# A change to a kernel

A Trainium2 kernel in raw Bass. Each change is traced through the code before it is run; then its result is given, and at the end why.

## The inputs

From the reference program:

~~~python
kernel_name = 'mk_flamingo_gated_d2_seqx_r4_202a75'
~~~

The reference program's inputs, by name, type and shape:

~~~text
x: float32 [4, 512, 256]
ctx_1024: float32 [4, 512, 256]
g_xattn: float32 [2]
g_ffn: float32 [2]
L0_xattn_Wq: float32 [256, 256]
L0_xattn_Wk: float32 [256, 256]
L0_xattn_Wv: float32 [256, 256]
L0_xattn_Wo: float32 [256, 256]
L0_ffn_w1s: float32 [256, 1024]
L0_ffn_w2s: float32 [256, 1024]
L0_ffn_w3s: float32 [1024, 256]
L0_ffn_W1: float32 [8, 256, 1024]
L0_ffn_W2: float32 [8, 256, 1024]
L0_ffn_W3: float32 [8, 1024, 256]
L0_ffn_Wg: float32 [256, 8]
L1_xattn_Wk: float32 [256, 256]
L1_xattn_Wv: float32 [256, 256]
L1_xattn_bv: float32 [256]
L1_xattn_Wq: float32 [256, 256]
L1_xattn_bq: float32 [256]
L1_xattn_Wo: float32 [256, 256]
L1_xattn_bo: float32 [256]
L1_ffn_W_exp: float32 [256, 1024]
L1_ffn_b_exp: float32 [1024]
L1_ffn_up_weights: float32 [10, 512, 2, 2]
L1_ffn_up_bias: float32 [1024]
L1_ffn_down_weights: float32 [10, 512, 2, 2]
L1_ffn_W_con: float32 [1024, 256]
L1_ffn_b_con: float32 [256]
L1_ffn_down_bias: float32 [256]
~~~

## The kernel

This version passes the check below. Parts that the changes do not touch are left out, as marked.

~~~python
from contextlib import ExitStack
import numpy as np
import concourse.bass as bass
from concourse import mybir
F32 = mybir.dt.float32
F32R = mybir.dt.float32r
I32 = mybir.dt.int32
U32 = mybir.dt.uint32
ALU = mybir.AluOpType
ACT = mybir.ActivationFunctionType
AX = mybir.AxisListType
P = 128
B, L, D = 4, 512, 256
T = B * L // P
TB = L // P
KD = D // P
NH = 16
DK = D // NH
F = 1024
KF = F // P
NE = 8
NT = T + NE - 1
# ... lines 23 to 26 left out
UNITS = T // 2
# ... lines 28 to 33 left out
def build(nc, x, ctxT, gates, wq0, wkv0, wo0, wg, wexp, wk1, wv1, wq1, wo1, bo1,
          weT, uplow, dnlow, high, cols, wc, bc, db, out):
    with ExitStack() as ctx:
# ... lines 37 to 40 left out
        def f32r(v):
            t = v.tensor
            if t.name not in twins:
                twins[t.name] = nc.alloc_sbuf_tensor_at(t.name + "_r", list(t.shape), F32R, offset=start[t.name])
            return bass.AP(tensor=twins[t.name], offset=v.offset, ap=[list(a) for a in v.ap])
# ... lines 46 to 50 left out
        ys = nc.dram_tensor("expert_rows", (NT * P, D), F32).ap()
# ... lines 52 to 54 left out
        WQ0 = sb("WQ0", [P, KD, D])
# ... lines 56 to 68 left out
        IDENT = sb("IDENT", [P, P])
# ... lines 70 to 72 left out
        GATE = sb("GATE", [P, 4])
        TG = sb("TG", [P, 4])
        IOTA8 = sb("IOTA8", [P, NE])
        IOTAM = sb("IOTAM", [P, T])
        IOTAT = sb("IOTAT", [1, NT])
        IOTAI = sb("IOTAI", [P, NE + T + NT], I32)
        IOTAX = sb("IOTAX", [P, P + 1 + NT + 1 + T], I32)
        IOTAF = sb("IOTAF", [P, P + 1 + NT + 1 + T])
        ROWNUM = IOTAF[:, 0:P]
        PARTNUM = IOTAF[:, P:P + 1]
        TILETOP = IOTAF[:, P + 1:P + 2 + NT]
        TILENUM = IOTAF[:, P + 2 + NT:P + 2 + NT + T]
        PRODQ = sb("PRODQ", [P, DK * DK * NH])
        PRODV = sb("PRODV", [P, DK * DK * NH])
        SHARED = sb("SHARED", [P, 2 * F])
        CTX = SHARED[:, 0:2 * KD * P].rearrange("p (r k t) -> p r k t", r=2, k=KD)
        PR = SHARED[:, 2 * KD * P:2 * KD * P + 2 * D].rearrange("p (r d) -> p r d", r=2)
        KV = SHARED[:, 2 * KD * P + 2 * D:2 * F].rearrange("p (r d) -> p r d", r=2)
        XN = sb("XN", [P, D])
        XH = sb("XH", [P, 2, D])
        XT = sb("XT", [P, KD, P])
# ... lines 94 to 113 left out
        INV = sb("INV", [P, NT], U32)
        SUMI = sb("SUMI", [P, NT])
        EI = sb("EI", [1, NT])
        GE = sb("GE", [1, NT, NE])
        SUM2 = sb("SUM2", [1, SLOTS, NT])
        TAB = sb("TAB", [1, 1 + SLOTS, NT], I32)
# ... lines 120 to 124 left out
        HB = SHARED[:, :].rearrange("p (r f) -> p r f", r=2)
# ... lines 126 to 138 left out
        PLACE = x2[:, after_rt:after_rt + T * 2 * NT].rearrange("p (t n) -> p t n", t=T)
        after_place = after_rt + T * 2 * NT
        TOPS = x2[:, after_place:after_place + T * (NT + 1)].rearrange("p (t n) -> p t n", t=T)
        HERE = flatV[:, KF * D:KF * D + T * P].rearrange("p (t m) -> p t m", t=T)
        TMPZ = EB[:, 1, :].rearrange("p (a d) -> p a d", a=4)
        WET = sb("WET", [P, KF, W1P])
        CTXB = [WET[:, :, :].rearrange("p c d -> p (c d)")[:, r * KD * L:(r + 1) * KD * L]
# ... lines 146 to 148 left out
        TMP = TMPH[:, :, :].rearrange("p a b -> p (a b)")
        BH = sb("BH", [P, KF])
        sf = SLOT[:, :, :].rearrange("p s w -> p (s w)")
        at = [0]
        def part(n):
            at[0] += n
            return sf[:, at[0] - n:at[0]]
# ... lines 156 to 162 stand in the diff
        H4 = part(KF * U).rearrange("p (c t) -> p c t", c=KF)
        TO = part(D)
        TY = part(D)
        CTXL1 = part(KD * L).rearrange("p (k t) -> p k t", k=KD)
        YG = part(TB * D).rearrange("p (t d) -> p t d", t=TB)
# ... lines 168 to 174 stand in the diff
        WVO = [WV1[:, k, :] for k in range(KD)]
        WVOL = [WO1[:, k, :] for k in range(KD)]
        BVB = HA[:, 0:KD, :]
        BVO = BIAS[:, 0, :]
        WEFFL = [G[:, :], HA[:, :, :].rearrange("p k t -> p (k t)")]
        MDNL = x2[:, 0:KF * D].rearrange("p (c d) -> p c d", c=KF)
        HF = [v.rearrange("p r d -> p (r d)") for v in (XS[:, :, :], XST[:, :, :, :].rearrange("p r k t -> p r (k t)"))]
# ... lines 182 to 186 left out
        STC = sb("STC", [P, TB, 6])
        MVC = sb("MVC", [P, TB, 2])
        VE = sb("VE", [P, TB])
        RS = sb("RS", [P, TB])
        BCD = sb("BCD", [P, D])
        PB = [ctx.enter_context(nc.psum_tensor(f"bank{i}", [P, 512], F32)) for i in range(8)]
        SCP = PB[0][:, 0:D]
        AOP = PB[0][:, D:2 * D]
        w_in = sem("w_in")
        wg_in = sem("wg_in")
# ... lines 197 to 207 left out
        tanh_s = sem("tanh_s")
        names = """qk_prod scores rowmax shifted exp_done sums a_ready av_read ln1_stats ln1_agg ln1_eps
        ln1_rstd xn_ready ln2_stats ln2_agg ln2_eps ln2_rstd xn2_ready x1_ready xT_done xT_sb q_done
# ... lines 211 to 222 left out
        slot_uses = sem("slot_uses")
# ... lines 224 to 239 left out
        ctx_split = sem("ctx_split")
# ... lines 241 to 244 left out
        ctx_in = [sem("ctx_in0"), sem("ctx_in1")]
# ... lines 246 to 250 left out
        d_xT_sb v_high q_high ctx_high fold_high sc_done nmax nmax_s p_done pT_done pT_hi pT_sb av_done rinv av_out x3_ready
# ... lines 252 to 254 left out
        ring_free = [sem(f"ring_free{i}") for i in range(3)]
# ... lines 256 to 279 left out
        def sweep_b(step):
            for t in range(NT + 2):
                step(lambda n: ((t - n) // 2, (t - n) % 2) if 0 <= t - n < NT else None)
        def num(jp):
            return 2 * jp[0] + jp[1]
        def tile(n):
            return n // 2, n % 2
# ... lines 287 to 299 stand in the diff
                if u and u < UNITS:
                    uses.append(("down", u - 1, 0))
            return {use: n for n, use in enumerate(uses)}
        RING = [PB[n] for n in (4, 6, 7)]
        RING_AT = ring_order()
        def ring(*use):
            n = RING_AT[use]
# ... lines 307 to 310 left out
            return bank[:, :].rearrange("p (q k t) -> p q k t", q=2, k=KD)
        def high_pair(n, bit, q):
            c0 = ((q >> bit) << (bit + 1)) | (q & ((1 << bit) - 1))
            cf = [HIC[:, n, bit, q, i:i + 1] for i in range(4)]
            if n:
                cf[1], cf[2] = cf[2], cf[1]
            return c0, c0 | (1 << bit), cf
# ... lines 318 to 324 stand in the diff
                t = 2 * j + par
                if not (isinstance(j, int) and j == 0):
                    sp.wait_ge(tile_in[par], 32 * j)
                    sp.wait_ge(s["kv_done"], t - 1)
                sp.dma_start(X[:, t, :], x[bass.ds(t * P, P), :]).then_inc(tile_in[par], 16)
                sp.dma_start(CTX[:, par, :, :],
# ... lines 331 to 333 left out
            for w, src in ((WQ0, wq0), (WKV0, wkv0)):
                sp.dma_start(w[:, :, :], src.rearrange("(k p) n -> p k n", p=P)).then_inc(w_in, 16)
            load_tile(0, 1)
            for w, src in ((WO0, wo0), (WG, wg)):
                sp.dma_start(w[:, :, :], src.rearrange("(k p) n -> p k n", p=P)).then_inc(wg_in, 16)
            sp.dma_start(GATE[:, :], gates.partition_broadcast(P)).then_inc(wg_in, 16)
# ... lines 340 to 371 left out
            for n in range(SLOTS, NE):
                base = sp.value_load(BASEI[0:1, n - 2:n - 1], min_val=1, max_val=NT + 1)
                sp.wait_ge(slot_uses, base)
                sp.dma_start(SLOT[:, n % SLOTS, :], wexp[n]).then_inc(slot_in[n % SLOTS], 16)
            sp.wait_ge(rt_ps, KF)
            def load_ctx(b):
                if b >= 2:
                    sp.wait_ge(c["sc_done"], TB * (b - 1))
                sp.dma_start(CTXB[b % 2], ctxT[:, b * L:(b + 1) * L].rearrange("(k p) t -> p k t", p=P))\
                    .then_inc(ctx_in[b % 2], 16)
            def outputs(b):
                for q in range(TB):
                    tile = b * TB + q
# ... lines 385 to 395 left out
        def _(gp):
            gp.memset(IDENT[:, :], 0.0).then_inc(consts, 1)
# ... lines 398 to 401 left out
            gp.affine_select(out=IDENT[:, :], in_=IDENT[:, :], compare_op=ALU.not_equal, fill=1.0,
# ... lines 403 to 408 left out
            gp.iota(IOTAI[:, NE + T:], pattern=[[1, NT]], base=0, channel_multiplier=0).then_inc(iotas, 1)
            gp.iota(IOTAX[:, 0:P], pattern=[[1, P]], base=0, channel_multiplier=0).then_inc(iotas, 1)
            gp.iota(IOTAX[:, P:P + 1], pattern=[[0, 1]], base=0, channel_multiplier=1).then_inc(iotas, 1)
            gp.iota(IOTAX[:, P + 1:P + 2 + NT], pattern=[[P, NT + 1]], base=0, channel_multiplier=0).then_inc(iotas, 1)
            gp.iota(IOTAX[:, P + 2 + NT:], pattern=[[1, T]], base=0, channel_multiplier=0).then_inc(iotas, 1)
# ... lines 414 to 443 left out
            def step(of):
                if (t3 := of(3)) is not None:
                    second_root(num(t3))
                if (t0 := of(0)) is not None:
# ... lines 448 to 450 left out
                    if first(t0, 1):
                        grown_up()
                    elif first(t0, 2):
                        value_bias()
                if (t1 := of(1)) is not None:
# ... lines 456 to 458 left out
                    for hf in range(2):
                        if not first(t1, 1):
# ... lines 461 to 493 left out
            def high(n, m, width, stage, at):
                for q in range(4):
# ... lines 496 to 502 left out
                    if at + q < NT:
# ... lines 504 to 527 left out
            gp.wait_ge(ys_out, 16 * NT)
            def gather(u):
                if u >= 2:
                    gp.wait_ge(x2_added, u - 1)
                for q in range(2):
                    t = 2 * u + q
                    gp.indirect_dma_start(out=YG[:, t % TB, :], out_offset=None, in_=ys,
# ... lines 535 to 545 left out
            for u in range(UNITS):
                if u + 2 < UNITS:
                    gather(u + 2)
                if u + 2 < UNITS:
# ... lines 550 to 552 left out
        def _(pe):
            def product(dst, lhs, rhs, chunks, signal=None):
                for k in range(chunks):
                    last = pe.matmul(dst, lhs(k), rhs(k), start=(k == 0), stop=(k == chunks - 1))
                if signal is not None:
                    last.then_inc(signal, 1)
            def flip(bank, src, signal, n=KD):
                for k in range(n):
                    last = pe.transpose(bank[:, k * P:(k + 1) * P], src[:, k * P:(k + 1) * P], IDENT[:, :])
                last.then_inc(signal, 1)
            pe.nop().then_inc(slot_uses, 1)
# ... lines 564 to 567 left out
            def up_half(t3, hf):
                n = 2 * num(t3) + hf
                for bank, w, done, free in ((PB[6], W1, "h1_done", "gelu_done"),
                                            (PB[7], W2, "h2_done", "mult_done")):
                    if not (first(t3, 1) and hf == 0):
                        pe.wait_ge(s[free], n)
                    for q in range(4):
                        m = 4 * hf + q
                        product(bank[:, q * P:(q + 1) * P], lambda k: w[:, k, m * P:(m + 1) * P],
                                lambda k: X2T[:, t3[1], k, :], KD, s[done] if q == 3 else None)
            def attended(t3):
                n3 = num(t3)
                pe.wait_ge(s["a_ready"], n3 + 1)
                if first(t3, 1):
                    pe.wait_ge(wg_in, 48)
# ... lines 583 to 585 left out
                flip(PB[3], AO[:, :], s["aT_done"])
            def out_rows(t3):
                n3 = num(t3)
                pe.wait_ge(s["aT_sb"], n3 + 1)
                if not first(t3, 1):
                    pe.wait_ge(s["lg_sb"], n3)
                product(PB[5][:, 0:D], lambda k: AT[:, k, :], lambda k: WO0[:, k, :], KD, s["o_done"])
            def down_rows(t4):
                n4 = num(t4)
                pe.wait_ge(s["mult_done"], 2 * n4 + 2)
                if not first(t4, 1):
                    pe.wait_ge(s["y_added"], n4)
                product(PB[2][:, 0:D], lambda k: HA[:, k, :], lambda k: W3[:, k, :], KF, s["y_done"])
            def normal_rows(t3):
                pe.wait_ge(s["xn2_ready"], num(t3) + 1)
                flip(PB[3], XH[:, t3[1], :], s["x2T_done"])
            def gate(t3):
                pe.wait_ge(s["x2T_sb"], num(t3) + 1)
                product(PB[5][:, 0:NE], lambda k: X2T[:, t3[1], k, :], lambda k: WG[:, k, :], KD, s["gate_done"])
            def step(of):
                t0, t3, t4 = of(0), of(3), of(4)
                if t3 is not None:
                    attended(t3)
# ... lines 609 to 620 stand in the diff
                    if first(t0, 2) and not first(t0, 1):
                        pair_products()
                if t4 is not None:
# ... lines 624 to 643 stand in the diff
                    for m in range(KD):
                        product(bank[:, m * D:(m + 1) * D], lambda k: a[:, k, m * P:(m + 1) * P], lambda k: b[:, k, :],
                                KD, pair_ps if m == KD - 1 else None)
                for m in range(KD):
                    product(PB[2][:, m:m + 1], lambda k: WK1[:, k, m * P:(m + 1) * P], lambda k: BQ[:, k:k + 1], KD,
                            pair_ps if m == KD - 1 else None)
            def fold_up():
                pe.wait_ge(pair_sb, 3)
                pe.wait_ge(bvb_ready, KD)
                product(PB[2][:, 0:D], lambda k: BVB[:, k, :], lambda k: WO1[:, k, :], KD, pair_ps)
                pe.wait_ge(e_up, 1)
                pe.wait_ge(we_in, 16)
                for m in range(KF):
                    if m >= 2:
                        pe.wait_ge(rt_sb, m - 1)
                    product(PB[6 + m % 2][:, 0:W1P], lambda k: GROW[:, 1, m * P:(m + 1) * P],
# ... lines 660 to 674 left out
            def inverse():
                for t in range(T):
                    if t % 8 == 0:
                        pe.wait_ge(here_ok, 3 + t // 8)
                    last = pe.matmul(PB[4][:, 0:2 * NT], f32r(HERE[:, t, :]), f32r(PLACE[:, t, :]),
# ... lines 680 to 708 left out
            def step_b(of):
                t0, t1, t2 = of(0), of(1), of(2)
                if t2 is not None:
                    n2 = num(t2)
                    slot2 = held_for.pop(n2)[0]
                    for r, free in enumerate(("hT_a", "hT_d")):
                        pe.wait_ge(e["b_mult"], 2 * n2 + 1 + r)
                        if not first(t2, 1):
                            pe.wait_ge(e[free], n2)
                        flip(PB[5 + r], HB[:, t2[1], r * 512:(r + 1) * 512], e["hT_done"], 4)
                if t0 is not None:
                    n = num(t0)
                    pe.wait_ge(xs_in[t0[1]], 16 * t0[0] + 16)
                    if not first(t0, 1):
                        pe.wait_ge(e["sT_sb"], n)
                    flip(PB[0], XS[:, t0[1], :], e["sT_done"])
                if t1 is not None:
# ... lines 726 to 730 left out
                    for hf in range(2):
                        for bank, at, done, free in ((PB[1 + hf], 0, "b_h1", "b_gelu"),
                                                     (PB[3 + hf], KD * F, "b_h2", "b_mult")):
                            if not first(t1, 1):
                                pe.wait_ge(e[free], 2 * n + hf - 1)
                            elif hf == 1:
                                pe.wait_ge(s["y_added"], T)
                            product(bank[:, :], lambda k: XST[:, t1[1], k, :],
# ... lines 739 to 741 left out
                if t2 is not None:
                    pe.wait_ge(e["hT_a"], n2 + 1)
                    pe.wait_ge(e["hT_d"], n2 + 1)
                    if not first(t2, 1):
                        pe.wait_ge(e["by_sb"], n2)
                    product(PB[7][:, 0:D], lambda k: HBT[:, k, :],
                            lambda k: SLOT[:, bass.ds(slot2, 1), 2 * KD * F + k * D:
                                           2 * KD * F + (k + 1) * D].rearrange("p o f -> p (o f)"),
                            KF, slot_uses)
                if t0 is not None and num(t0) + 1 < NT:
                    held_for[num(t0) + 1] = placed(num(t0) + 1)
            sweep_b(step_b)
            def fill(use, make):
                bank, k, before = ring(*use)
                if before:
                    pe.wait_ge(ring_free[k], before)
                make(bank, ring_full[k])
            def flips(bank, at, u, ready, signal):
                for q in range(2):
                    pe.wait_ge(c[ready], 2 * u + q + 1)
                    for k in range(KD):
                        last = pe.transpose(bank[:, (KD * q + k) * P:(KD * q + k + 1) * P],
                                            XNC[:, at + q, k * P:(k + 1) * P], IDENT[:, :])
# ... lines 765 to 773 left out
            def queries(u):
                pe.wait_ge(c["c_xT_sb"], u + 1)
                def make(bank, full):
                    for m in range(KD):
                        at = slice(m * P, (m + 1) * P)
                        parts(bank[:, m * U:(m + 1) * U], lambda k: (WQK[k][:, at], WQKL[k][:, at]),
                              lambda k: (XN3T[:, k, :], XN3TL[:, k, :]), KD, full if m == KD - 1 else None)
                fill(("queries", u), make)
            def values(b, r):
                pe.wait_ge(ctx_split, b + 1)
                cx, cl = CTXH[b % 2], CTXB[b % 2]
                def make(bank, full):
                    for h in range(2):
                        at = slice((2 * r + h) * P, (2 * r + h + 1) * P)
                        parts(bank[:, h * D:(h + 1) * D], lambda k: (cx[:, k, at], cl[:, k, at]),
                              lambda k: (WVO[k], WVOL[k]), KD, full if h else None)
                fill(("values", b, r), make)
# ... lines 791 to 798 left out
            def down(d, q):
                pe.wait_ge(c["h_split"], 4 * d + 4)
                if d == 0:
                    for i in range(4):
                        _, k, before = ring("fold", i)
                        pe.wait_ge(ring_free[k], before + 1)
# ... lines 805 to 808 left out
            def scores(n):
                b, at = n // TB, slice(n % 2 * P, (n % 2 + 1) * P)
                if n % 2 == 0:
                    _, k, before = ring("queries", n // 2)
                    pe.wait_ge(ring_free[k], before + 1)
                if n:
                    pe.wait_ge(c["p_done"], n)
                parts(PB[1][:, :], lambda k: (QT[:, k, at], QTL[:, k, at]),
                      lambda k: (CTXH[b % 2][:, k, :], CTXB[b % 2][:, k, :]), KD, c["sc_done"])
            def flip_weights(n):
# ... lines 819 to 821 left out
                flip(PB[2], PS[:, n % 2, :], c["pT_done"], TB)
            def attend(n):
                if n % TB == 0:
                    for r in range(2):
                        _, k, before = ring("values", n // TB, r)
                        pe.wait_ge(ring_free[k], before + 1)
                pe.wait_ge(c["pT_sb"], n + 1)
# ... lines 829 to 835 stand in the diff
                    fold(3)
                if has_down:
                    down(u - 2, 1)
                if has_up:
                    flips(PB[5], 2, u - 1, "d_xn", "d_xT")
                flip_weights(2 * u)
                scores(2 * u + 1)
                if has_up:
                    up(u - 1, 0)
                attend(2 * u)
                if has_up:
                    up(u - 1, 1)
                flip_weights(2 * u + 1)
                if has_next:
                    flips(PB[0], 0, u + 1, "c_xn", "c_xT")
                if has_up:
                    up(u - 1, 2)
                    up(u - 1, 3)
                attend(2 * u + 1)
                if has_values:
                    for r in range(2):
                        values((u + 1) // 2, r)
                if has_next:
                    queries(u + 1)
                if has_up:
                    down(u - 1, 0)
            def last_rows():
                d = UNITS - 1
# ... lines 864 to 886 left out
            def fold_down():
                pe.wait_ge(rt_high, 1)
                pe.wait_ge(e["hT_d"], NT)
                pe.wait_ge(e["by_sb"], NT)
                for n in range(KF):
# ... lines 892 to 894 left out
                    for h in range(2):
                        last = pe.transpose(FOLD[n % 4][:, h * P:(h + 1) * P],
                                            RT[:, m0 + h, k * P:(k + 1) * P], IDENT[:, :])
                    last.then_inc(wm_ps, 1)
            def fold(i):
                def make(bank, full):
                    for h in range(2):
                        m = 2 * i + h
                        product(bank[:, h * D:(h + 1) * D], lambda k: EC[:, m * P:(m + 1) * P],
                                lambda k: Z[:, m, :], 1, full if h else None)
                fill(("fold", i), make)
            pe.wait_ge(c_in, 16 * 5)
            fold_down()
            pe.wait_ge(pair_split, 2)
            values(0, 0)
# ... lines 910 to 915 stand in the diff
            fold(2)
            sweep_cd(unit)
# ... lines 918 to 925 stand in the diff
                if not first(t4, 1):
                    act.wait_ge(s["mult_done"], n - 1)
                act.activation(G[:, hf * 512:(hf + 1) * 512], PB[6][:, :], ACT.Gelu).then_inc(s["gelu_done"], 1)
            def attended(t3):
                act.wait_ge(s["aT_done"], num(t3) + 1)
                act.activation(AT[:, :, :].rearrange("p k t -> p (k t)"), PB[3][:, 0:D], ACT.Copy)\
                    .then_inc(s["aT_sb"], 1)
            def normal_rows(t3):
# ... lines 934 to 939 stand in the diff
            def step(of):
                t0, t1, t3, t4 = of(0), of(1), of(3), of(4)
                if t4 is not None:
                    gelu(t4, 0)
                if t3 is not None:
# ... lines 945 to 950 stand in the diff
                    if not first(t0, 2):
# ... lines 952 to 958 stand in the diff
                    act.wait_ge(s["shifted"], n1 + 1)
                    if not first(t1, 2):
                        act.wait_ge(s["av_prod"], 2 * n1 - 2)
                        act.wait_ge(s["sums"], n1 - 1)
                    act.activation(PR[:, t1[1], :], SC[:, :], ACT.Exp, scale=float(DK) ** -0.5)\
# ... lines 964 to 973 stand in the diff
                    fold_up()
            def pair_products():
                for n, (dst, src) in enumerate(((WQ1[:, :, :].rearrange("p k d -> p (k d)"), PB[6][:, :]),
                                                (WV1[:, :, :].rearrange("p k d -> p (k d)"), PB[7][:, :]),
                                                (BK[:, :], PB[2][:, 0:KD]))):
                    act.wait_ge(pair_ps, n + 1)
                    act.activation(dst, src, ACT.Copy).then_inc(pair_sb, 1)
            def fold_up():
                act.wait_ge(pair_ps, 4)
                act.activation(BVO, PB[2][:, 0:D], ACT.Copy).then_inc(pair_sb, 1)
                for m in range(KF):
                    act.wait_ge(rt_ps, m + 1)
                    act.activation(RT[:, m, :], PB[6 + m % 2][:, 0:W1P], ACT.Copy).then_inc(rt_sb, 1)
# ... lines 987 to 1002 left out
            def step_b(of):
                t0, t1, t2 = of(0), of(1), of(2)
                if t2 is not None:
                    n2 = num(t2)
                    act.wait_ge(e["hT_done"], 2 * n2 + 1)
                    act.activation(HBT[:, 0:4, :].rearrange("p k t -> p (k t)"), PB[5][:, :], ACT.Copy)\
                        .then_inc(e["hT_a"], 1)
                if t0 is not None:
                    n = num(t0)
                    act.wait_ge(e["sT_done"], n + 1)
                    act.activation(XST[:, t0[1], :, :].rearrange("p k t -> p (k t)"), PB[0][:, 0:D], ACT.Copy)\
                        .then_inc(e["sT_sb"], 1)
                if t1 is not None:
                    n = num(t1)
                    for hf in range(2):
                        act.wait_ge(e["b_h1"], 2 * n + hf + 1)
                        if not first(t1, 1):
# ... lines 1020 to 1022 left out
                if t2 is not None:
                    act.wait_ge(slot_uses, n2 + 2)
                    if not first(t2, 1):
                        act.wait_ge(ys_out, 16 * n2)
                    act.activation(YS[:, :], PB[7][:, 0:D], ACT.Copy).then_inc(e["by_sb"], 1)
# ... lines 1028 to 1031 left out
            def copies(bank, u, turned, dst, signal):
                act.wait_ge(c[turned], u + 1)
                act.activation(f32r(pair(dst)), by_row_tile(bank), ACT.Copy).then_inc(c[signal], 1)
            def queries(u):
                bank, k, before = ring("queries", u)
                act.wait_ge(ring_full[k], before + 1)
                for m in range(KD):
                    act.activation(f32r(QT[:, m, :]), bank[:, m * U:(m + 1) * U], ACT.Identity,
                                   bias=BK[:, m:m + 1]).then_inc(c["q_high"], 1)
# ... lines 1041 to 1047 stand in the diff
                n = 4 * d + i
                act.wait_ge(ring_full[k], before + 1)
                if n >= 2:
                    act.wait_ge(c["h_split"], n - 1)
                for h, signal in enumerate((c["h_first"], ring_free[k])):
                    m = 2 * i + h
                    act.activation(HF[i % 2][:, h * U:(h + 1) * U], bank[:, h * U:(h + 1) * U], ACT.Gelu,
                                   bias=BH[:, m:m + 1]).then_inc(signal, 1)
                act.wait_ge(c["h_first"], n + 1)
                act.wait_ge(ring_free[k], before + 1)
                act.activation(f32r(H4[:, 2 * i:2 * i + 2, :].rearrange("p c t -> p (c t)")), HF[i % 2], ACT.Copy)\
# ... lines 1059 to 1067 left out
            def context(b):
                act.wait_ge(ctx_in[b % 2], 16 * (b // 2) + 16)
                act.activation(f32r(CTXH[b % 2].rearrange("p k t -> p (k t)")),
                               CTXB[b % 2].rearrange("p k t -> p (k t)"), ACT.Copy).then_inc(c["ctx_high"], 1)
            def flipped_weights(n):
                act.wait_ge(c["pT_done"], n + 1)
                act.activation(f32r(PT.rearrange("p k t -> p (k t)")), PB[2][:, :], ACT.Copy)\
                    .then_inc(c["pT_hi"], 1)
            def unit(u, has_up, has_down, has_next, has_second, has_values):
                weights(2 * u)
                if u == 0:
                    fold(3)
                if has_up:
                    copies(PB[5], u - 1, "d_xT", XN4T, "d_xT_hi")
                flipped_weights(2 * u)
                weights(2 * u + 1)
                if has_up:
                    hidden(u - 1, 0)
                    hidden(u - 1, 1)
                flipped_weights(2 * u + 1)
                if has_next:
                    copies(PB[0], u + 1, "c_xT", XN3T, "c_xT_hi")
                if has_up:
                    hidden(u - 1, 2)
                    hidden(u - 1, 3)
                if has_values:
                    for r in range(2):
# ... lines 1095 to 1102 stand in the diff
                act.activation(f32r(WEFF[:, k, m0 * P:(m0 + 2) * P]), FOLD[n % 4][:, 0:2 * P], ACT.Copy)\
                    .then_inc(wm_high, 1)
            def fold(i):
                bank, k, before = ring("fold", i)
                act.wait_ge(ring_full[k], before + 1)
                act.activation(f32r(MDN[:, 2 * i:2 * i + 2, :].rearrange("p c d -> p (c d)")), bank[:, :], ACT.Copy)\
                    .then_inc(c["fold_high"], 1)
# ... lines 1110 to 1115 stand in the diff
            fold(2)
            sweep_cd(unit)
            copies(PB[5], UNITS - 1, "d_xT", XN4T, "d_xT_hi")
            for i in range(4):
                hidden(UNITS - 1, i)
        @block.vector
        def _(dve):
# ... lines 1123 to 1126 left out
            def scores(t1):
                n, par = num(t1), t1[1]
                dve.wait_ge(s["q_done"], n + 1)
                dve.wait_ge(s["kv_sb"], n + 1)
                dve.tensor_tensor(
# ... lines 1132 to 1134 left out
                    ALU.mult).then_inc(s["qk_prod"], 1)
            def score_sums(t1):
                dve.wait_ge(s["qk_prod"], num(t1) + 1)
# ... lines 1138 to 1140 left out
            def add_attended(t3):
                n3 = num(t3)
                dve.wait_ge(s["o_done"], n3 + 1)
                if first(t3, 1):
                    dve.wait_ge(tanh_s, 1)
                dve.scalar_tensor_tensor(X[:, n3, :], PB[5][:, 0:D], TG[:, 0:1], X[:, n3, :],
# ... lines 1147 to 1159 left out
            def shift(t1):
                n = num(t1)
                dve.wait_ge(s["rowmax"], n + 1)
                if not first(t1, 1):
# ... lines 1164 to 1172 left out
            def normal_rows(t3):
                n3 = num(t3)
                dve.wait_ge(s["ln2_rstd"], n3 + 1)
                if not first(t3, 2):
# ... lines 1177 to 1180 left out
            def attended(t2):
# ... lines 1182 to 1194 left out
                if not first(t2, 1):
# ... lines 1196 to 1199 left out
            def add_shared(t4):
                n4 = num(t4)
                dve.wait_ge(s["y_done"], n4 + 1)
                dve.scalar_tensor_tensor(X[:, n4, :], PB[2][:, 0:D], TG[:, 2:3], X[:, n4, :],
                                         ALU.mult, ALU.add).then_inc(s["y_added"], 1)
            def step(of):
# ... lines 1206 to 1238 left out
                if t0 is not None:
                    n0 = num(t0)
                    dve.wait_ge(s["ln1_rstd"], n0 + 1)
                    if not first(t0, 1):
                        dve.wait_ge(s["xT_done"], n0)
                    dve.tensor_scalar(XN[:, :], X[:, n0, :], MV[:, 0, 0:1], MV[:, 0, 3:4],
                                      ALU.subtract, ALU.mult).then_inc(s["xn_ready"], 1)
# ... lines 1246 to 1312 left out
            def places():
# ... lines 1314 to 1325 left out
                link(dve.tensor_tensor(TOPS, col(POSF[:, :], NT + 1), row(TILETOP, T), ALU.is_ge))
                link(dve.tensor_reduce(POSM[:, :], TOPS[:, :, 1:], AX.X, ALU.add))
            def one_hots():
                link(dve.scalar_tensor_tensor(POSM[:, :], POSM[:, :], -float(P), POSF[:, :], ALU.mult, ALU.add))
                link(dve.tensor_tensor(TOPS[:, :, 0:NT], TOPS[:, :, 0:NT], TOPS[:, :, 1:], ALU.subtract))
                dve.tensor_tensor(f32r(PLACE[:, :, 0:NT]), TOPS[:, :, 0:NT], col(TILENUM, NT), ALU.mult)\
                    .then_inc(here_ok, 1)
                dve.tensor_scalar(f32r(PLACE[:, :, NT:]), TOPS[:, :, 0:NT], PARTNUM, None, ALU.mult)\
# ... lines 1334 to 1339 left out
            def inverse():
                dve.wait_ge(inv_ps, 1)
                dve.tensor_copy(SUMI[:, :], PB[4][:, NT:2 * NT]).then_inc(inv_ok, 1)
                dve.wait_ge(inv_ok, 1)
                dve.scalar_tensor_tensor(INV[:, :], PB[4][:, 0:NT], float(P), SUMI[:, :], ALU.mult, ALU.add)\
                    .then_inc(inv_ok, 1)
            def expert_of_tiles():
                b1 = BASE[0:1, :]
                link(dve.tensor_tensor(GE[:, :, :], row(b1, NT), col(IOTAT[:, :], NE), ALU.is_le))
                link(dve.tensor_reduce(EI[:, :], GE[:, :, :], AX.X, ALU.add))
                link(dve.tensor_scalar(EI[:, :], EI[:, :], -1.0, None, ALU.add))
                link(dve.tensor_tensor(GE[:, :, :], row(IOTA8[0:1, :], NT), col(EI[:, :], NE), ALU.is_le))
# ... lines 1352 to 1361 left out
            dve.tensor_copy(IOTAT[:, :], IOTAI[0:1, NE + T:NE + T + NT]).then_inc(iotaf, 1)
# ... lines 1363 to 1368 left out
            def step_b(of):
# ... lines 1370 to 1375 left out
                if t1 is not None:
                    n = num(t1)
                    for hf in range(2):
                        dve.wait_ge(e["b_gelu"], 2 * n + hf + 1)
                        dve.wait_ge(e["b_h2"], 2 * n + hf + 1)
                        if not first(t1, 2):
# ... lines 1382 to 1385 left out
                if t0 is not None and first(t0, 4):
# ... lines 1387 to 1390 left out
                elif t0 is not None and first(t0, 6):
# ... lines 1392 to 1402 left out
            def lower(lo, value, high, done):
                dve.tensor_tensor(f32r(lo), value, rounded(high), ALU.subtract).then_inc(done, 1)
            def first_stage(q):
                c0, c1, cf = high_pair(1, HIGH - 1, q)
                for i, (src, k) in enumerate(((c0, 0), (c1, 1), (c0, 2), (c1, 3))):
                    dve.tensor_scalar(TMPZ[:, i, :], Z[:, src, :], cf[k], None, ALU.mult).then_inc(z_first, 1)
                dve.wait_ge(z_first, 6 * q + 4)
                dve.tensor_tensor(Z[:, c0, :], TMPZ[:, 0, :], TMPZ[:, 1, :], ALU.add).then_inc(z_first, 1)
                dve.tensor_tensor(Z[:, c1, :], TMPZ[:, 2, :], TMPZ[:, 3, :], ALU.add).then_inc(z_first, 1)
                dve.wait_ge(z_first, 6 * q + 6)
            sweep_b(step_b)
            dve.wait_ge(pair_sb, 4)
            dve.wait_ge(ctx_in[0], 16)
            flat = [v[0].rearrange("p k t -> p (k t)") for v in (CTXB, CTXH)]
            dve.tensor_copy(f32r(flat[1]), flat[0]).then_inc(c["ctx_high"], 1)
            dve.wait_ge(c["ctx_high"], 1)
            lower(flat[0], flat[0], flat[1], ctx_split)
            dve.wait_ge(late_in, 16 * 4)
            dve.tensor_tensor(BCD[:, :], BIAS[:, 2, :], BIAS[:, 3, :], ALU.add).then_inc(bcd_ready, 1)
            dve.tensor_tensor(BVO, BVO, BIAS[:, 1, :], ALU.add).then_inc(bcd_ready, 1)
            for n in range(KF):
                k, m0 = n // 4, 2 * (n % 4)
                dve.wait_ge(wm_high, n + 1)
                lower(WEFFL[k][:, m0 * P:(m0 + 2) * P], FOLD[n % 4][:, 0:2 * P],
                      WEFF[:, k, m0 * P:(m0 + 2) * P], wm_sb)
            def lower_fold(i):
                bank, k, _ = ring("fold", i)
                dve.wait_ge(c["fold_high"], i + 1)
                lower(MDNL[:, 2 * i:2 * i + 2, :].rearrange("p c d -> p (c d)"), bank[:, :],
                      MDN[:, 2 * i:2 * i + 2, :].rearrange("p c d -> p (c d)"), ring_free[k])
            def lower_context(b):
                dve.wait_ge(c["ctx_high"], b + 1)
                low, high = [v[b % 2].rearrange("p k t -> p (k t)") for v in (CTXB, CTXH)]
                lower(low, low, high, ctx_split)
            def lower_values(b, r):
# ... lines 1438 to 1445 stand in the diff
                for m in range(KD):
                    last = dve.scalar_tensor_tensor(f32r(QTL[:, m, :]), bank[:, m * U:(m + 1) * U], BK[:, m:m + 1],
                                                    rounded(QT[:, m, :]), ALU.add, ALU.subtract)
                last.then_inc(ring_free[k], 1)
            def lower_rows(bank, u, high, dst, lo, signal):
                dve.wait_ge(c[high], u + 1)
                lower(pair(lo), by_row_tile(bank), pair(dst), c[signal])
            def lower_hidden(d, i):
                dve.wait_ge(c["h_high"], 4 * d + i + 1)
                lower(H4L[:, 2 * i:2 * i + 2, :].rearrange("p c t -> p (c t)"), HF[i % 2],
# ... lines 1456 to 1463 left out
            def norm_rows(u, at, rstd, turned, ready):
                dve.wait_ge(c[rstd], u + 1)
                if u:
                    dve.wait_ge(c[turned], u)
# ... lines 1468 to 1470 left out
            def next_rows(u):
                dve.wait_ge(gathered[u % 2], 32 * (u // 2) + 32)
                at = slice(2 * u % TB, 2 * u % TB + 2)
                dve.scalar_tensor_tensor(X[:, 2 * u:2 * u + 2, :], YG[:, at, :], TG[:, 2:3], X[:, 2 * u:2 * u + 2, :],
# ... lines 1475 to 1480 left out
            def finish(m, bank, full, value, freed):
# ... lines 1482 to 1486 left out
                dve.scalar_tensor_tensor(X[:, m, :], TY, TG[:, 3:4], X[:, m, :], ALU.mult, ALU.add)\
                    .then_inc(c["fin_ready"], 1)
            def finish_ring(d, q):
                bank, k, before = ring("down", d, q)
                finish(2 * d + q, bank, ring_full[k], before + 1, ring_free[k])
# ... lines 1492 to 1499 left out
            def shares(m):
# ... lines 1501 to 1503 left out
                lower(PTL.rearrange("p k t -> p (k t)"), PB[2][:, :], PT.rearrange("p k t -> p (k t)"), c["pT_sb"])
            def attended(m):
                dve.wait_ge(c["av_done"], m + 1)
# ... lines 1507 to 1510 left out
                dve.scalar_tensor_tensor(X[:, m, :], TO, TG[:, 1:2], X[:, m, :], ALU.mult, ALU.add)\
# ... lines 1512 to 1514 left out
            def unit(u, has_up, has_down, has_next, has_second, has_values):
                largest(2 * u)
                if u == 0:
                    lower_fold(3)
                    norm_rows(1, 0, "c_rstd", "c_xT", "c_xn")
                if has_down:
                    finish_ring(u - 2, 1)
                if has_up:
                    lower_rows(PB[5], u - 1, "d_xT_hi", XN4T, XN4TL, "d_xT_sb")
                shares(2 * u)
                largest(2 * u + 1)
                if has_up:
                    lower_hidden(u - 1, 0)
                attended(2 * u)
                if has_up:
                    lower_hidden(u - 1, 1)
                shares(2 * u + 1)
                if has_next:
                    lower_rows(PB[0], u + 1, "c_xT_hi", XN3T, XN3TL, "c_xT_sb")
                if has_second:
                    next_rows(u + 2)
                    next_stats(u + 2)
                if has_up:
                    lower_hidden(u - 1, 2)
                    lower_hidden(u - 1, 3)
                attended(2 * u + 1)
                norm_eps(u, 2, "d_agg", "d_eps")
                if has_values:
                    for r in range(2):
                        lower_values((u + 1) // 2, r)
                if has_next:
                    lower_queries(u + 1)
# ... lines 1547 to 1563 stand in the diff
            next_stats(1)
            lower_queries(0)
            lower_fold(2)
            sweep_cd(unit)
            finish_ring(UNITS - 2, 1)
            lower_rows(PB[5], UNITS - 1, "d_xT_hi", XN4T, XN4TL, "d_xT_sb")
            for i in range(4):
                lower_hidden(UNITS - 1, i)
# ... lines 1572 to 1624 left out
~~~

## The check

Each version is built for the chip and then run in the instruction-level simulator with its race detector on. The run must end, and the outputs must be finite and agree with the reference within bounds. A version can fail by a data race, a semaphore race, a deadlock, NaN or inf, wrong values, a read of memory that it has not written, or a refusal by the build. The simulator fills memory that was never written with NaN and refuses most reads of bytes that still belong to an earlier tile.

## Change 1, to the kernel above

~~~diff
--- before.py
+++ after.py
@@ -156,7 +156,7 @@
         XN3T = part(KD * U).rearrange("p (k t) -> p k t", k=KD)
         XN4T = part(KD * U).rearrange("p (k t) -> p k t", k=KD)
         QT = part(KD * U).rearrange("p (k t) -> p k t", k=KD)
-        V1 = part(TB * D).rearrange("p (t d) -> p t d", t=TB)
+        V1 = [part(TB * D).rearrange("p (t d) -> p t d", t=TB) for _ in range(2)]
         PS = part(2 * L).rearrange("p (r t) -> p r t", r=2)
         PT = part(L).rearrange("p (k t) -> p k t", k=TB)
         XNC = part(TB * D).rearrange("p (r d) -> p r d", r=TB)
@@ -168,7 +168,7 @@
         XN3TL, XN4TL, QTL = [part(KD * U).rearrange("p (k t) -> p k t", k=KD) for _ in range(3)]
         PTL = part(L).rearrange("p (k t) -> p k t", k=TB)
         assert at[0] <= SLOTS * WS
-        V1L = SHARED[:, 0:TB * D].rearrange("p (t d) -> p t d", t=TB)
+        V1L = [SHARED[:, r * TB * D:(r + 1) * TB * D].rearrange("p (t d) -> p t d", t=TB) for r in range(2)]
         CTXH = [WKV0[:, :, :].rearrange("p a b -> p (a b)").rearrange("p (k t) -> p k t", k=KD), CTXL1]
         WQK = [WQ1[:, k, :] for k in range(KD)]
         WQKL = [WK1[:, k, :] for k in range(KD)]
@@ -287,13 +287,14 @@
         def first(jp, n):
             return isinstance(jp[0], int) and num(jp) < n
         def ring_order():
-            uses = [("values", 0, 0), ("values", 0, 1), ("fold", 0), ("fold", 1), ("queries", 0), ("fold", 2), ("fold", 3)]
+            uses = [("values", 0, 0), ("values", 0, 1), ("fold", 0), ("values", 1, 0), ("values", 1, 1), ("fold", 1),
+                    ("queries", 0), ("fold", 2), ("fold", 3)]
             for u in range(UNITS + 1):
                 if u >= 2:
                     uses.append(("down", u - 2, 1))
                 if u:
                     uses += [("up", u - 1, i) for i in range(4)]
-                if u % 2 and u + 1 < UNITS:
+                if u > 1 and u % 2 and u + 1 < UNITS:
                     uses += [("values", (u + 1) // 2, r) for r in range(2)]
                 if u + 1 < UNITS:
                     uses.append(("queries", u + 1))
@@ -318,7 +319,8 @@
         FOLD = [PB[n] for n in (6, 7, 1, 2)]
         def sweep_cd(unit):
             for u in range(UNITS):
-                unit(u, u > 0, u > 1, u + 1 < UNITS, u + 2 < UNITS, u % 2 == 1 and u + 1 < UNITS)
+                unit(u, u > 0, u > 1, u + 1 < UNITS, u + 2 < UNITS,
+                     u > 1 and u % 2 == 1 and u + 1 < UNITS)
         @block.sync
         def _(sp):
             def load_tile(j, par):
@@ -609,12 +611,15 @@
                     out_rows(t3)
                 if t4 is not None:
                     up_half(t4, 1)
+                if t0 is not None and first(t0, 1):
+                    warm(PB[0], 24)
+                    turned(t0)
+                    pe.wait_ge(w_in, 32)
+                    queries(t0)
                 if t0 is not None:
                     n = num(t0)
                     pe.wait_ge(tile_in[t0[1]], 32 * t0[0] + 32)
-                    if first(t0, 1):
-                        pe.wait_ge(w_in, 32)
-                    else:
+                    if not first(t0, 1):
                         pe.wait_ge(s["kv_sb"], n)
                     product(PB[4][:, :], lambda k: CTX[:, t0[1], k, :], lambda k: WKV0[:, k, :], KD,
                             s["kv_done"])
@@ -624,20 +629,27 @@
                     down_rows(t4)
                 if t3 is not None:
                     normal_rows(t3)
-                if t0 is not None:
-                    pe.wait_ge(s["xn_ready"], n + 1)
-                    if not first(t0, 1):
-                        pe.wait_ge(s["qk_prod"], n)
-                    flip(PB[1], XN[:, :], s["xT_done"])
+                if t0 is not None and not first(t0, 1):
+                    turned(t0)
                 if t3 is not None:
                     gate(t3)
-                if t0 is not None:
-                    pe.wait_ge(s["xT_sb"], n + 1)
-                    product(PB[1][:, 0:D], lambda k: XT[:, k, :], lambda k: WQ0[:, k, :], KD, s["q_done"])
+                if t0 is not None and not first(t0, 1):
+                    queries(t0)
                 if t3 is not None:
                     up_half(t3, 0)
                 if t0 is not None and first(t0, 2) and not first(t0, 1):
                     fold_up()
+            def warm(bank, n):
+                for _ in range(n):
+                    pe.matmul(bank[:, 0:P], IDENT[:, :], IDENT[:, :], start=True, stop=True)
+            def turned(t0):
+                pe.wait_ge(s["xn_ready"], num(t0) + 1)
+                if not first(t0, 1):
+                    pe.wait_ge(s["qk_prod"], num(t0))
+                flip(PB[1], XN[:, :], s["xT_done"])
+            def queries(t0):
+                pe.wait_ge(s["xT_sb"], num(t0) + 1)
+                product(PB[1][:, 0:D], lambda k: XT[:, k, :], lambda k: WQ0[:, k, :], KD, s["q_done"])
             def pair_products():
                 pe.wait_ge(c_in, 16 * 5)
                 for bank, a, b in ((PB[6], WQ1, WK1), (PB[7], WV1, WO1)):
@@ -829,7 +841,7 @@
                 if n:
                     pe.wait_ge(c["av_out"], n)
                 parts(PB[3][:, 0:D], lambda k: (PT[:, k, :], PTL[:, k, :]),
-                      lambda k: (V1[:, k, :], V1L[:, k, :]), TB, c["av_done"])
+                      lambda k: (V1[n // TB % 2][:, k, :], V1L[n // TB % 2][:, k, :]), TB, c["av_done"])
             def unit(u, has_up, has_down, has_next, has_second, has_values):
                 scores(2 * u)
                 if u == 0:
@@ -910,6 +922,8 @@
             pe.wait_ge(wm_sb, KF)
             values(0, 1)
             fold(0)
+            for r in range(2):
+                values(1, r)
             flips(PB[0], 0, 0, "c_xn", "c_xT")
             fold(1)
             queries(0)
@@ -918,8 +932,6 @@
             last_rows()
         @block.scalar
         def _(act):
-            act.wait_ge(wg_in, 48)
-            act.activation(TG[:, :], GATE[:, :], ACT.Tanh).then_inc(tanh_s, 1)
             def gelu(t4, hf):
                 n = 2 * num(t4) + hf
                 act.wait_ge(s["h1_done"], n + 1)
@@ -934,6 +946,10 @@
                 act.wait_ge(s["x2T_done"], num(t3) + 1)
                 act.activation(X2T[:, t3[1], :, :].rearrange("p k t -> p (k t)"), PB[3][:, 0:D], ACT.Copy)\
                     .then_inc(s["x2T_sb"], 1)
+            def turned(t0):
+                act.wait_ge(s["xT_done"], num(t0) + 1)
+                act.activation(XT[:, :, :].rearrange("p k t -> p (k t)"), PB[1][:, 0:D], ACT.Copy)\
+                    .then_inc(s["xT_sb"], 1)
             def logits(t3):
                 act.wait_ge(s["gate_done"], num(t3) + 1)
                 act.activation(LG[:, num(t3), :], PB[5][:, 0:NE], ACT.Copy).then_inc(s["lg_sb"], 1)
@@ -945,6 +961,8 @@
                     attended(t3)
                 if t4 is not None:
                     gelu(t4, 1)
+                if t0 is not None and first(t0, 1):
+                    turned(t0)
                 if t0 is not None:
                     n = num(t0)
                     act.wait_ge(s["kv_done"], n + 1)
@@ -952,7 +970,10 @@
                         act.wait_ge(s["qk_prod"], n - 1)
                         act.wait_ge(s["av_prod"], 2 * n - 2)
                     act.activation(KV[:, t0[1], :], PB[4][:, :], ACT.Copy).then_inc(s["kv_sb"], 1)
-                    if first(t0, 2) and not first(t0, 1):
+                    if first(t0, 1):
+                        act.wait_ge(wg_in, 48)
+                        act.activation(TG[:, :], GATE[:, :], ACT.Tanh).then_inc(tanh_s, 1)
+                    elif first(t0, 2):
                         pair_products()
                 if t1 is not None:
                     n1 = num(t1)
@@ -964,10 +985,8 @@
                         .then_inc(s["exp_done"], 1)
                 if t3 is not None:
                     normal_rows(t3)
-                if t0 is not None:
-                    act.wait_ge(s["xT_done"], num(t0) + 1)
-                    act.activation(XT[:, :, :].rearrange("p k t -> p (k t)"), PB[1][:, 0:D], ACT.Copy)\
-                        .then_inc(s["xT_sb"], 1)
+                if t0 is not None and not first(t0, 1):
+                    turned(t0)
                 if t3 is not None:
                     logits(t3)
                 if t0 is not None and first(t0, 2) and not first(t0, 1):
@@ -1041,7 +1060,7 @@
             def values(b, r):
                 bank, k, before = ring("values", b, r)
                 act.wait_ge(ring_full[k], before + 1)
-                act.activation(f32r(V1[:, 2 * r:2 * r + 2, :].rearrange("p t d -> p (t d)")), bank[:, :],
+                act.activation(f32r(V1[b % 2][:, 2 * r:2 * r + 2, :].rearrange("p t d -> p (t d)")), bank[:, :],
                                ACT.Copy).then_inc(c["v_high"], 1)
             def hidden(d, i):
                 bank, k, before = ring("up", d, i)
@@ -1095,8 +1114,9 @@
                         values((u + 1) // 2, r)
                 if has_next:
                     queries(u + 1)
-                if has_second and u % 2 == 0:
+                if has_second and u and u % 2 == 0:
                     context(u // 2 + 1)
+            context(1)
             for n in range(KF):
                 k, m0 = n // 4, 2 * (n % 4)
                 act.wait_ge(wm_ps, n + 1)
@@ -1110,6 +1130,8 @@
             values(0, 0)
             values(0, 1)
             fold(0)
+            for r in range(2):
+                values(1, r)
             copies(PB[0], 0, "c_xT", XN3T, "c_xT_hi")
             fold(1)
             queries(0)
@@ -1438,8 +1460,8 @@
                 bank, k, _ = ring("values", b, r)
                 at = slice(2 * r, 2 * r + 2)
                 dve.wait_ge(c["v_high"], 2 * b + r + 1)
-                lower(V1L[:, at, :].rearrange("p t d -> p (t d)"), bank[:, :],
-                      V1[:, at, :].rearrange("p t d -> p (t d)"), ring_free[k])
+                lower(V1L[b % 2][:, at, :].rearrange("p t d -> p (t d)"), bank[:, :],
+                      V1[b % 2][:, at, :].rearrange("p t d -> p (t d)"), ring_free[k])
             def lower_queries(u):
                 bank, k, _ = ring("queries", u)
                 dve.wait_ge(c["q_high"], KD * u + KD)
@@ -1547,17 +1569,20 @@
                 norm_rows(u, 2, "d_rstd", "d_xT", "d_xn")
                 if has_second:
                     norm_rows(u + 2, 0, "c_rstd", "c_xT", "c_xn")
-                if has_second and u % 2 == 0:
+                if has_second and u and u % 2 == 0:
                     lower_context(u // 2 + 1)
                 if has_up:
                     finish_ring(u - 1, 0)
             dve.wait_ge(bcd_ready, 2)
+            lower_context(1)
             lower_values(0, 0)
+            lower_values(0, 1)
+            lower_fold(0)
             next_rows(0)
             next_stats(0)
-            lower_values(0, 1)
+            lower_values(1, 0)
             norm_rows(0, 0, "c_rstd", "c_xT", "c_xn")
-            lower_fold(0)
+            lower_values(1, 1)
             lower_rows(PB[0], 0, "c_xT_hi", XN3T, XN3TL, "c_xT_sb")
             lower_fold(1)
             next_rows(1)
~~~

### Trace

1. The diff, in order.
- V1 becomes two slot-region buffers.
- V1L becomes two halves of SHARED.
- `ring_order` takes values(1,0) and values(1,1) between fold 0 and fold 1. The u=1 entries go, and `sweep_cd` matches.
- PE: on the first trip 24 `warm` matmuls go into PB[0], then `turned` and `queries` on PB[1] precede the KV product. `w_in` 32 is waited before `queries`.
- PE `attend` indexes V1 and V1L by `n // TB % 2`, and the prologue gains values(1,r).
- ACT: Tanh moves behind the first KV copy, and the first XT copy moves ahead of it.
- ACT: `values` is indexed by `b % 2`. `context(1)` moves from unit 0 to just before the `wm_ps` loop, and values(1,r) join the prologue.
- DVE: `lower_values` is indexed. `lower_context(1)` moves to after `bcd_ready`, and the prologue order changes.

2. Space. With U=256, the printed parts were XN3T, XN4T and QT (1536), V1 1024, PS 1024, PT 512, XNC 1024, H4 2048, TO+TY 512, CTXL1 1024, YG 1024, three low parts 1536 and PTL 512, or 11776 words. The new sum is 12800. One expert holds 2·2·1024 + 8·256 = 6144 words. Is SLOTS 2 or 3? Its line is left out. `EI` is the count of `b1 <= t` minus one, so BASE holds starts. The load of expert n waits on index n-2, the start of expert n-2, which is the end of expert n-3. That reading gives three slots, or 18432 words, so the assert holds; two slots would give 12288 and refuse. The reading favours three but is not printed. V1L ends at 2·1024 = 2048, exactly SHARED's width.

3. Names. PE defines `queries(t0)` and later `queries(u)` in one function. Does step call the wrong one? The second definition stands after `sweep_b(step_b)`, and the first sweep must precede that, so the early binding is the one used. The `turned` parameters of `copies` and `norm_rows` only shadow locally.

4. First trip of phase A. PE waits `xn_ready` 1, flips into PB[1], waits `w_in` 32, then `xT_sb` 1. ACT's first instruction is `turned`, which waits `xT_done` 1 and increments `xT_sb`. It then waits `kv_done` 1, which PE raises after `queries`. DVE makes `xn_ready` from `ln1_rstd`; the printed ACT step produces no rstd, so no cycle is visible. Both weight DMAs are covered by the full 32, and the KV product follows that wait on PE.

5. `warm` reads IDENT and writes PB[0]. Any wait for `consts` on PE would be in left-out lines right after the `nop`; this cannot be settled. Score writes in PB[0] would follow DVE's wait for `q_done`, and matmuls complete in order, so the warm writes come first.

6. Tanh waits `wg_in` 48, and those loads need nothing from ACT. `add_attended` still waits `tanh_s` 1 at its first trip. The `elif first(t0, 2)` keeps `pair_products` on tile 1 only.

7. Ring. With three banks: values00 takes k0, values01 k1, fold0 k2, values10 k0, values11 k1, fold1 k2, queries0 k0, fold2 k1, fold3 k2. PE fills in that order, and ACT drains values 0, fold 0, values 1, fold 1, queries 0, fold 2. DVE frees values00, 01, fold0, 10, 11, fold1, queries0, fold2. The orders agree. `v_high` thresholds 2b+r+1 are 1, 2, 3, 4 in ACT order.

8. Later trips. Unit 3 makes values(2) in V1[0], last read by tiles 0 to 3 in units 0 and 1. Unit 5 makes values(3) in V1[1], last read in units 2 and 3. PE issues those attends earlier and the ring signals follow. Contexts 2 and 3 come from units 2 and 4, so `ctx_split` 3 and 4 are reachable. Unit 7 makes none.

9. Does `context(1)` overwrite expert weights? CTXH[1] is CTXL1, inside SLOT. ACT's last `step_b` trip waits `slot_uses` n2+2 = NT+1, raised by the last product that reads SLOT. Those reads are finished, and this hazard closes there.

10. `ctx_high` now. DVE after its sweep: `dve.wait_ge(pair_sb, 4)`, `dve.wait_ge(ctx_in[0], 16)`, `dve.tensor_copy(f32r(flat[1]), flat[0]).then_inc(c["ctx_high"], 1)`, then `dve.wait_ge(c["ctx_high"], 1)`. ACT: `context(1)` waits only `act.wait_ge(ctx_in[b % 2], 16 * (b // 2) + 16)`, which is `ctx_in[1]` at 16, and its activation also does `.then_inc(c["ctx_high"], 1)`. Formerly this increment came at the end of ACT's unit 0, behind weights that need scores. Scores need queries and context, and values(0,·) waited `ctx_split` 1, which follows DVE's wait. That chain ordered the two increments.

11. Is there still a chain? ACT reaches `context(1)` through `slot_uses` NT+1, which needs DVE's last `hT_d`. That is before DVE's `tensor_copy`, not after it. `pair_sb` 4 was raised in phase A. `ctx_in[0]` and `ctx_in[1]` are independent DMAs. ACT's `wm_ps` wait stands after the new call. No printed wait places ACT's increment after DVE's wait. Lines 1028 to 1031 are unseen, though the call itself stands directly before the loop.

12. Consequence. The value 1 can come from ACT's copy of context 1 while DVE's copy of context 0 is unfinished. The wait exists for DVE's own read-after-write: `lower` reads `flat[1]` and overwrites `flat[0]`. The Trainium skill's VectorE page says its DRAIN does not make a same-engine read-after-write safe, so queue order does not replace the semaphore. Either increment can meet the wait for 1. The later wait for 2 in `lower_context(1)` needs both and is sound.

13. Ranking. The unordered increments of `ctx_high` are an ambiguity on every schedule, even if DVE usually arrives first. The slot count and the IDENT wait rest on unseen lines and rank below. No deadlock was found. The forecast is a semaphore race at DVE's `wait_ge(c["ctx_high"], 1)`.

Verdict before the run: it fails with a semaphore race (chance of passing: 14 in 100).

### Result

The version failed with a semaphore race.

~~~text
SemaphoreRace: Activation (I-7863) increments semaphore 225:ctx_high from 1 to 2 and is not ordered after DVE (I-9139)'s wait for it >= 1, which can be met by DVE (I-9137) (incremented it to 1) and also by this update: on hardware the wait may pass after either.
~~~

## Trying a fix

Steps 10 to 12 found this fault: I-7863 is ACT's `context(1)` raising `ctx_high` from 1 to 2, I-9137 DVE's `tensor_copy`, and I-9139 DVE's wait for 1. The repair puts ACT's increment after that wait; `ctx_split` 1 follows it on DVE.

~~~diff
--- before.py
+++ after.py
@@ -1086,4 +1086,5 @@
                     .then_inc(c["p_done"], 1)
             def context(b):
+                act.wait_ge(ctx_split, b)
                 act.wait_ge(ctx_in[b % 2], 16 * (b // 2) + 16)
                 act.activation(f32r(CTXH[b % 2].rearrange("p k t -> p (k t)")),
~~~

Each `context(b)` now follows DVE's lowering of context b-1, so its `ctx_high` increment follows the wait for b. DVE needs only earlier ACT work to raise `ctx_split` 1, and the increment to b+1 itself follows `context(b)`, so neither a cycle nor an ambiguous count is visible. Hidden risks are the wait that covers IDENT before `warm` and left-out users of SHARED or the moved slots; they leave moderate doubt. Chance of passing: 80 in 100.

The patched version passed the check.

The pass confirms that `context(1)` ordered behind `ctx_split` 1 removes the race; the patched version was not run on a chip. It cures the fault and gives up the overlap of ACT's copy, and the `wm_ps` loop behind it, with DVE's split of context 0. The forecast's "needs only earlier ACT work" omits `dve.wait_ge(ctx_in[0], 16)`. One wait before the prologue's `context(1)` would also do, as later calls were already ordered.

## Why change 1 failed

The message reports an increment that a wait does not count but that could meet it. Such an increment is safe when it is ordered after the wait, or after the increments that the wait counts; here it was ordered after neither. Before the change, ACT's `context(1)` ended unit 0, behind scores and values that needed `ctx_split` 1.

A chip could be harmed, timing permitting (not run): `lower` could read CTXH[0] while its copy is in flight.

The trace in hindsight. The forecast was right. Steps 10 to 12 decided it, and they hold. Recounted: 11776 and 12800 words, 6144 per expert, contexts 2 and 3 from units 2 and 4. Step 2 (slot count) and step 5 (the wait for IDENT) rested on left-out lines. The patched version keeps both V1 buffers and the 24 `warm` matmuls, so its pass settles that the space suffices and that the simulator accepts the IDENT read. In step 13, "usually arrives first" was a guess; the message shows only that DVE was first in that run.

To carry over. When a producer call on one engine is hoisted ahead of work that used to hold it back, list every wait on the semaphore it increments and check, for each wait that does not count the moved increment, that the increment still comes after that wait or after the increments that the wait counts.
